# A change to a kernel

A Trainium2 kernel in raw Bass. Each change is traced through the code before it is run; then its result is given, and at the end why.

## The inputs

From the reference program:

~~~python
kernel_name = 'mk_adj_ffn_d1_adj_r2_9a0968'
~~~

The reference program's inputs, by name, type and shape:

~~~text
x: float32 [512, 128]
adj: int32 [512, 512]
L0_gnn_h_neigh: float32 [512, 128]
L0_gnn_Wq: float32 [128, 128]
L0_gnn_bq: float32 [128]
L0_gnn_Wk: float32 [128, 128]
L0_gnn_bk: float32 [128]
L0_gnn_Wv: float32 [128, 128]
L0_gnn_bv: float32 [128]
L0_gnn_Wo: float32 [128, 128]
L0_gnn_bo: float32 [128]
L0_gnn_E: float32 [2, 128]
L0_ffn_w1s: float32 [255, 128]
L0_ffn_b1s: float32 [255]
L0_ffn_w2s: float32 [255, 128, 128]
L0_ffn_b2s: float32 [255, 128]
~~~

## The kernel

This version passes the check below. Parts that the changes do not touch are left out, as marked.

~~~python
from contextlib import ExitStack
import concourse.bass as bass
from concourse import mybir
F32 = mybir.dt.float32
I32 = mybir.dt.int32
F16 = mybir.dt.float16
BF16 = mybir.dt.bfloat16
AX_X = mybir.AxisListType.X
ALU = mybir.AluOpType
ACT = mybir.ActivationFunctionType
P = 128
N_TOK = 512
N_NEIGH = 512
D = 128
HEADS = 8
DH = D // HEADS
TILES = N_TOK // P
# ... lines 18 to 20 left out
LEVELS = DEPTH + 1
NODES = 2 ** LEVELS - 1
NODES_PAD = 2 ** LEVELS
LEAVES = 2 ** DEPTH
LEAF0 = LEAVES - 1
EPS = 1e-5
MASKED = 1e9
SCALE = float(DH) ** -0.5
RING = 4
# ... lines 30 to 44 stand in the diff
NORMALISED = (19, 27, 32)
V_COLS = 32
TINY = 1e-30
WARM_UP = 12
FILLERS = (10, 5, 5)
PARTS = 3
# ... lines 51 to 54 left out
SPLIT_AT = 3 * (NODES_PAD // W2_PARTS)
Q_SLICES = ((0, P), (P, N_TOK))
TILE_SLICES = tuple((lo // P, hi // P) for lo, hi in Q_SLICES)
GROUPS = ((0, 2), (2, 4))
WQ, WK, WV, WO = 0, SIDE, 2 * SIDE, 2 * SIDE + 1
BQ, BK, EDGE = 0, SIDE, 2 * SIDE
BIASES = 2 * D + NODES
BV, BO, B1 = 0, D, 2 * D
# ... lines 63 to 90 stand in the diff
    with ExitStack() as ctx:
        def sb(name, shape, dt=F32):
            return ctx.enter_context(nc.sbuf_tensor(name, shape, dt))
        def ps(name):
            return ctx.enter_context(nc.psum_tensor(name, [P, 512], F32))
        def sem(name):
            return ctx.enter_context(nc.semaphore(name))
        def view(tensor, lo, size, dt, pattern, **dims):
            return tensor.rearrange("p a n -> p (a n)").bitcast(dt)[:, lo:lo + size].rearrange(pattern, **dims)
        w2 = sb("w2", [P, NODES_PAD, D])
# ... lines 101 to 110 left out
        row_sb = sb("row_sb", [P, BIASES])
        w1_sb = sb("w1_sb", [P, NODES])
# ... lines 113 to 115 left out
        ones_row = sb("ones_row", [1, P])
        before = sb("before", [P, P], F16)
        count_row = sb("count_row", [P, N_TOK], F16)
        tile_row = sb("tile_row", [P, TILES + 1])
        node_col = sb("node_col", [P, 2], F16)
# ... lines 121 to 128 left out
        h_sb, o_sb = (row_pair[:, i, :].rearrange("p (t d) -> p t d", d=D) for i in range(2))
        h_t = sb("h_t", [P, N_TOK])
        early = sb("early", [P, SUMS + 1, TILES * D])
# ... lines 132 to 136 left out
        o_t = sb("o_t", [P, N_TOK])
        x1 = sb("x1", [P, TILES, D])
        h_p = sb("h_p", [P, TILES, 2, D], F16)
        sides = sb("sides", [P, TILES, LEAVES, 2], F16)
        token_path = sb("token_path", [P, TILES, NODES_PAD + 2], F16)
# ... lines 142 to 148 stand in the diff
        pos = sb("pos", [P, TILES])
# ... lines 150 to 156 stand in the diff
        counts_sb = sb("counts_sb", [P, 2, TILES + 1])
        entries = sb("entries", [1, TILES], I32)
        token_s = sb("token_s", [P, TILES], I32)
        k_st = view(early[:], 0, 2 * SIDE * N_NEIGH, BF16, "p (i g n) -> p i g n", i=2, g=SIDE)
        q_st = view(early[:], 2 * SIDE * N_NEIGH, 3 * SIDE * N_TOK, BF16, "p (i g n) -> p i g n", i=3, g=SIDE)
        spare = w2[:, SPLIT_AT:, :]
# ... lines 163 to 174 left out
        perm = view(prob[:], 0, TILES * N_TOK, F16, "p (t s) -> p t s", s=N_TOK)
        chosen = view(prob[:], TILES * N_TOK, 2 * TILES * NODES_PAD, F16, "p (c k) -> p c k", c=2)
        nodes = row_room[0:1, :].bitcast(I32)
        prod = prob_t[:].rearrange("p a n -> p (a n)").rearrange("p (t n) -> p t n", n=NODES_PAD)
        coef_t = prod.rearrange("p t n -> p (t n)").rearrange("p (c n) -> p c n", c=2)
        place_l = o_t[:].rearrange("p (t n) -> p t n", n=LEAVES)
        hs_t = msg
        acc = view(early[:], 0, (SUMS + 1) * TILES * D, F32, "p (j t d) -> p j t d", t=TILES, d=D)
        result = x1
        s_ps = ctx.enter_context(nc.psum_tensor("s_ps", [P, 4, 512], F32))
        score_ps = [s_ps[:, i, :] for i in range(RING)]
        turn_ps = [ps(f"turn_ps{i}") for i in range(2)]
        aux_ps = ps("aux_ps")
        misc_ps = ps("misc_ps")
        o_ps = [b[:, 0:2 * P] for b in (aux_ps, misc_ps)]
        back_ps = [b[:, 2 * P:4 * P].rearrange("p (h c) -> p h c", c=V_COLS) for b in (aux_ps, misc_ps)]
        product_ps = [s_ps[:, j, 0:D] for j in range(HALF)] + [
            b[:, 0:D] for b in (turn_ps[0], turn_ps[1], aux_ps, misc_ps)]
        x_in, adj_in, w_in, neigh_in = sem("x_in"), sem("adj_in"), sem("w_in"), sem("neigh_in")
        col_in, row_in, b2_zero, b2_in, w1_in = (
            sem("col_in"), sem("row_in"), sem("b2_zero"), sem("b2_in"), sem("w1_in"))
        w2_in = [sem(f"w2_in{i}") for i in range(W2_PARTS)]
        consts, consts2, msg_ready, mask_ready = sem("consts"), sem("consts2"), sem("msg_ready"), sem("mask_ready")
        veps_ready, rstd_ready, h_ready, ht_ready = (
            sem("veps_ready"), sem("rstd_ready"), sem("h_ready"), sem("ht_ready"))
        x_biased, v_ready, v_done, h_turned, idle_ready = (
            sem("x_biased"), sem("v_ready"), sem("v_done"), sem("h_turned"), sem("idle_ready"))
        v_room = sem("v_room")
        lane_ready, sides_ready, bq_ready = sem("lane_ready"), sem("sides_ready"), sem("bq_ready")
        k_done = sem("k_done")
        k_moved, k_first, k_second, k_third = (
            [sem(f"{what}{g}") for g in range(SIDE)] for what in ("k_moved", "k_first", "k_second", "k_third"))
        q_done, q_moved, q_first, q_second, q_mixed, q_third = (
            [sem(f"{what}{i}") for i in range(len(Q_SLICES))]
            for what in ("q_done", "q_moved", "q_first", "q_second", "q_mixed", "q_third"))
        scored, masked, exped, turned, summed = (
            sem("scored"), sem("masked"), sem("exped"), sem("turned"), sem("summed"))
        moved = [sem(f"moved{i}") for i in range(2)]
        o_out, o_back, o_scaled, o_moved = sem("o_out"), sem("o_back"), sem("o_scaled"), sem("o_moved")
        vstep = sem("vstep")
        o_turned, ot_ready, projected, x1_ready = (
            sem("o_turned"), sem("ot_ready"), sem("projected"), sem("x1_ready"))
        h_split, node_scored, path_ready, leaves_counted, leaf_count_ready = (
            sem("h_split"), sem("node_scored"), sem("path_ready"), sem("leaves_counted"),
            sem("leaf_count_ready"))
# ... lines 220 to 228 stand in the diff
            sem("listed"), sem("lists_ready"))
        picked_ready, weighted, picked_split, weight_sorted, coef_ready, coef_turned, coef_t_ready = (
            sem("picked_ready"), sem("weighted"), sem("picked_split"), sem("weight_sorted"), sem("coef_ready"),
            sem("coef_turned"), sem("coef_t_ready"))
        prod_ready, deep_picked = sem("prod_ready"), sem("deep_picked")
        lengths_ready = sem("lengths_ready")
        biased, bias_moved, acc_zero, zero_ready = (
            sem("biased"), sem("bias_moved"), sem("acc_zero"), sem("zero_ready"))
        multiplied = [sem(f"multiplied{j}") for j in range(STEP)]
        added = [sem(f"added{i}") for i in range(len(DVE_BANKS))]
        scaled = [sem(f"scaled{i}") for i in range(len(ACT_BANKS))]
        pooled = [sem(f"pooled{i}") for i in range(len(ACT_BANKS) // POOL_SUMS)]
# ... lines 241 to 252 stand in the diff
        block = ctx.enter_context(nc.Block())
        @block.sync
        def _(sp):
            sp.dma_start(x_sb[:], x.rearrange("(t p) d -> p t d", p=P)).then_inc(x_in, 16)
            sp.dma_start(msg[:], neigh_t).then_inc(neigh_in, 16)
            sp.dma_start(adj_sb, adj.rearrange("(t p) n -> p t n", p=P)).then_inc(adj_in, 16)
            sp.wait_ge(b2_zero, 1)
            sp.dma_start(b2_sb[:, 0, :], b2[0:P, :]).then_inc(b2_in, 16)
            sp.dma_start(b2_sb[0:NODES - P, 1, :], b2[P:NODES, :]).then_inc(b2_in, 16)
            sp.wait_ge(adj_in, 16)
            sp.wait_ge(w1_in, 16)
            per = NODES_PAD // W2_PARTS
            for i in range(W2_PARTS):
                n0, n1 = i * per, min((i + 1) * per, NODES)
                if n0 == SPLIT_AT:
# ... lines 268 to 273 stand in the diff
            nc.gpsimd.memset(mhalf[:], -0.5).then_inc(consts, 1)
            pool.wait_ge(consts, 1)
            nc.gpsimd.affine_select(out=ident[:], in_=ident[:], compare_op=ALU.not_equal, fill=1.0,
                                    base=0, pattern=[[-1, P]], channel_multiplier=1).then_inc(consts, 1)
            nc.gpsimd.iota(lane[:], [[1, 1]], base=0, channel_multiplier=1).then_inc(lane_ready, 1)
# ... lines 279 to 284 left out
            for i, (t0, t1) in enumerate(TILE_SLICES):
# ... lines 286 to 289 left out
            nc.gpsimd.memset(w2[:, NODES:NODES_PAD, :], 0.0).then_inc(consts2, 1)
            nc.gpsimd.memset(token_path[:], 0.0).then_inc(consts2, 1)
            nc.gpsimd.memset(before[:], 1.0).then_inc(consts2, 1)
            pool.wait_ge(consts2, 4)
            nc.gpsimd.memset(path[:, :, 0:1], 1.0).then_inc(consts2, 1)
            nc.gpsimd.affine_select(out=before[:], in_=before[:], compare_op=ALU.is_gt, fill=0.0,
                                    base=0, pattern=[[1, P]], channel_multiplier=-1).then_inc(consts2, 1)
            nc.gpsimd.iota(count_row[:], [[1, N_TOK]], base=0, channel_multiplier=0,
# ... lines 298 to 304 stand in the diff
            nc.gpsimd.memset(ones_row[:], 1.0).then_inc(consts2, 1)
            pool.wait_ge(row_in, 16)
            pool.wait_ge(h_ready, 2)
            nc.gpsimd.tensor_tensor(x_sb[:], x_sb[:], row_sb[:, BO:BO + D].unsqueeze(1).to_broadcast([P, TILES, D]),
                                    ALU.add).then_inc(x_biased, 1)
            for i, (t0, t1) in enumerate(GROUPS):
                pool.wait_ge(veps_ready, 3 + i)
# ... lines 312 to 367 stand in the diff
            act.dma_start(col_sb[:], cols).then_inc(col_in, 16)
            act.dma_start(w_sb[:], w_t.rearrange("p (m o) -> p m o", o=D)).then_inc(w_in, 16)
            act.preload_act_table(ACT.Exp)
            act.dma_start(row_sb[:], rows.to_broadcast([P, BIASES])).then_inc(row_in, 16)
            act.dma_start(w1_sb[:], w1_t).then_inc(w1_in, 16)
            def keys(g):
                act.wait_ge(k_done, g + 1)
                nc.scalar.activation(k_0[:, g, :], score_ps[g], ACT.Identity, bias=col_sb[:, BK + g:BK + g + 1]
                                     ).then_inc(k_moved[g], 1)
                nc.scalar.activation(k_f[:, g, :], score_ps[g], ACT.Identity, bias=col_sb[:, BK + g:BK + g + 1]
                                     ).then_inc(k_moved[g], 1)
            def key_second(g):
                act.wait_ge(k_first[g], 2)
                nc.scalar.activation(k_1[:, g, :], k_r[:, g, :], ACT.Copy).then_inc(k_second[g], 1)
# ... lines 382 to 386 left out
            def query_first(i):
                lo, hi = Q_SLICES[i]
                act.wait_ge(q_moved[i], SIDE)
                nc.scalar.activation(q_st[:, 0, :, lo:hi], q_f[:, :, lo:hi], ACT.Copy).then_inc(q_first[i], 1)
# ... lines 391 to 402 left out
            for u in range(UNITS + LAG):
                v = u - LAG
                if v >= 0 and v % 2 == 0:
# ... lines 406 to 408 left out
                    nc.scalar.activation(slots[v % SLOTS], turn_ps[0][:], ACT.Copy).then_inc(moved[0], 1)
                if u < UNITS:
                    t, h = divmod(u, HEADS)
                    act.wait_ge(masked, u + 1)
                    nc.scalar.activation(prob[:, u % RING, :], prob[:, u % RING, :], ACT.Exp,
                                         bias=negmax[:, t, h:h + 1], scale=-1.0).then_inc(exped, 1)
# ... lines 415 to 424 left out
            for i, (t0, t1) in enumerate(GROUPS):
                act.wait_ge(o_turned, i + 1)
                nc.scalar.activation(o_t[:, t0 * P:t1 * P], turn_ps[i][:, t0 * P:t1 * P], ACT.Copy
                                     ).then_inc(ot_ready, 1)
            for i, (t0, t1) in enumerate(GROUPS):
                act.wait_ge(h_turned, 3 + i)
                nc.scalar.activation(h_t[:, t0 * P:t1 * P], turn_ps[i][:, t0 * P:t1 * P], ACT.Copy
                                     ).then_inc(ht_ready, 1)
            act.preload_act_table(ACT.Gelu)
            for i in range(len(ACT_BANKS)):
# ... lines 435 to 441 stand in the diff
            for l, room in ((DEPTH, x_sb), (DEPTH - 1, h_sb)):
                n = 2 ** l
                for t in range(TILES):
                    nc.scalar.activation(room[:, t, 0:n], prod[:, t, n - 1:2 * n - 1], ACT.Copy,
# ... lines 446 to 448 left out
            nc.scalar.activation(picked[:], picked[:], ACT.Abs).then_inc(weighted, 1)
            act.wait_ge(weighted, 1)
            nc.scalar.activation(picked[:], picked[:], ACT.Gelu).then_inc(weighted, 1)
            act.wait_ge(path_sorted, 1)
# ... lines 453 to 494 stand in the diff
                for _ in range(n):
                    nc.tensor.matmul(s_ps[:, 3, :], ones_h[:], count_row[:], start=True, stop=True)
            def transposes(bank, src, done, t0=0, t1=TILES):
                for t in range(t0, t1):
                    last = nc.tensor.transpose(bank[:, t * P:(t + 1) * P], src[:, t, :], ident[:])
                last.then_inc(done, 1)
# ... lines 501 to 503 left out
            def queries(i, g, bank):
                lo, hi = Q_SLICES[i]
                nc.tensor.matmul(bank, w_sb[:, WQ + g, :], h_t[:, lo:hi], start=True, stop=True
# ... lines 507 to 520 left out
            for m in range(NT):
                last = nc.tensor.matmul(aux_ps[:, m * D:(m + 1) * D], msg[:, m * P:(m + 1) * P],
# ... lines 523 to 613 left out
            pe.wait_ge(o_moved, GROUPS[0][1])
# ... lines 615 to 621 left out
            for i, (t0, t1) in enumerate(GROUPS):
                pe.wait_ge(ot_ready, i + 1)
                for t in range(t0, t1):
                    last = nc.tensor.matmul((misc_ps, aux_ps)[i][:, t * D:(t + 1) * D], o_t[:, t * P:(t + 1) * P],
                                            w_sb[:, WO, :], start=True, stop=True)
                last.then_inc(projected, 1)
            pe.wait_ge(row_in, 16)
            for t in range(TILES):
                nc.tensor.matmul(s_ps[:, t // 2, (t % 2) * NODES_PAD:(t % 2) * NODES_PAD + NODES],
                                 ones_row[:], row_sb[0:1, B1:], start=(t % 2 == 0), stop=False)
            for i, (t0, t1) in enumerate(GROUPS):
                keep_busy((4, 3)[i])
                pe.wait_ge(h_ready, 3 + i)
                transposes(turn_ps[i], h_sb, h_turned, t0, t1)
            pe.wait_ge(w1_in, 16)
            for i, (t0, t1) in enumerate(GROUPS):
                pe.wait_ge(ht_ready, 3 + i)
                for t in range(t0, t1):
# ... lines 640 to 646 stand in the diff
                                        start=(t == 0), stop=(t == TILES - 1))
            last.then_inc(leaves_counted, 1)
            keep_busy(1)
            pe.wait_ge(leaf_count_ready, 1)
            for t in range(TILES):
                dst = turn_ps[0][:, t * LEAVES:(t + 1) * LEAVES]
                nc.tensor.matmul(dst, leaf_count[:], before[:], start=True, stop=False)
                for other in range(t):
                    nc.tensor.matmul(dst, ones_h[:], path[:, other, LEAF0:NODES], start=False, stop=False)
                last = nc.tensor.matmul(dst, before[:], path[:, t, LEAF0:NODES], start=False, stop=True)
            last.then_inc(placed, 1)
            def by_order(dst, s, values, stop=True):
                n = len(values(0))
                for t in range(TILES):
                    for i, value in enumerate(values(t)):
                        last = nc.tensor.matmul(dst, perm[:, t, s * P:(s + 1) * P], value,
                                                start=(t == 0 and i == 0), stop=(t == TILES - 1 and i == n - 1))
                return last
            keep_busy(5)
            pe.wait_ge(pos_ready, 1)
# ... lines 667 to 673 stand in the diff
            nc.tensor.matmul(misc_ps[:, 0:TILES], before[:], active_h[:, 0, :], start=True, stop=True)
            nc.tensor.matmul(misc_ps[:, TILES:2 * TILES], ones_h[:], active_h[:, 0, :], start=True, stop=False)
            nc.tensor.matmul(misc_ps[:, TILES:2 * TILES], before[:], active_h[:, 1, :], start=False, stop=True)
            for c in range(2):
                last = nc.tensor.matmul(misc_ps[0:1, 2 * TILES:3 * TILES], ones_h[:, 0:1], active_h[:, c, :],
                                        start=(c == 0), stop=(c == 1))
            last.then_inc(ranked, 1)
            pe.wait_ge(perm_ready, 1)
            for s in range(TILES):
# ... lines 683 to 749 stand in the diff
            def then(ins):
                steps[0] += 1
                ins.then_inc(vstep, 1)
                dve.wait_ge(vstep, steps[0])
            def statistics(src, t0=0, t1=TILES):
                for t in range(t0, t1):
                    ins = nc.vector.bn_stats(stats[:, t, :], src[:, t, :])
                then(ins)
                for t in range(t0, t1):
                    ins = nc.vector.bn_aggr(mv[:, t, :], stats[:, t, :])
                then(ins)
                nc.vector.tensor_scalar(veps[:, t0:t1], mv[:, t0:t1, 1], EPS, None, ALU.add).then_inc(veps_ready, 1)
            def normalise(src, nth, t0=0, t1=TILES):
                dve.wait_ge(rstd_ready, nth)
                for t in range(t0, t1):
                    ins = nc.vector.tensor_scalar(h_sb[:, t, :], src[:, t, :], mv[:, t, 0:1],
                                                  rstd[:, t:t + 1], ALU.subtract, ALU.mult)
                ins.then_inc(h_ready, 1)
            def split(src, parts, done, at=0):
                for i in range(len(parts)):
                    nc.vector.tensor_copy(parts[i], src).then_inc(done, 1)
                    at += 1
                    if i < len(parts) - 1:
                        dve.wait_ge(done, at)
                        nc.vector.tensor_tensor(src, src, parts[i], ALU.subtract).then_inc(done, 1)
# ... lines 775 to 909 left out
            for l in range(DEPTH):
                n, at = 2 ** l, 2 ** l - 1
                child = path[:, :, 2 * at + 1:2 * at + 1 + 2 * n].rearrange("p t (n c) -> p t n c", c=2)
                ins = nc.vector.tensor_tensor(child, sides[:, :, at:at + n, :], path[:, :, at:at + n].unsqueeze(3
# ... lines 914 to 920 left out
            nc.vector.tensor_tensor(prod[:, :, 0:NODES], node_scores[:, :, 0:NODES], path[:, :, 0:NODES],
                                    ALU.mult).then_inc(prod_ready, 1)
            dve.wait_ge(placed, 1)
            for t in range(TILES):
                ins = nc.vector.tensor_tensor_reduce(out=place_l[:, t, :], in0=turn_ps[0][:, t * LEAVES:(t + 1) * LEAVES],
# ... lines 926 to 931 left out
            for t in range(TILES):
                ins = nc.vector.tensor_scalar(perm[:, t, :], count_row[:], pos[:, t:t + 1], None, ALU.is_equal)
            ins.then_inc(perm_ready, 1)
            dve.wait_ge(counted, 1)
            counts = aux_ps[:, 0:2 * (TILES + 1)].rearrange("p (c t) -> p c t", c=2)
            nc.vector.tensor_copy(counts_sb[:], counts).then_inc(counts_moved, 1)
# ... lines 938 to 940 left out
            then(nc.vector.tensor_tensor(active[:].rearrange("p (c t) -> p c t", c=2), counts_sb[:, :, 0:TILES],
                                         counts_sb[:, :, 1:], ALU.is_gt))
            dve.wait_ge(prod_ready, 1)
            for l in range(DEPTH - 1):
                ins = nc.vector.tensor_reduce(picked[:, :, l], prod[:, :, 2 ** l - 1:2 ** (l + 1) - 1], AX_X, ALU.add)
            ins.then_inc(picked_ready, 1)
            dve.wait_ge(ranked, 1)
# ... lines 948 to 959 stand in the diff
            nc.vector.tensor_reduce(weight_s[:], parts, AX_X, ALU.add).then_inc(weights_added, 1)
            dve.wait_ge(weights_added, 1)
            dve.wait_ge(path_s_ready, 1)
            for l in (DEPTH, *range(DEPTH)):
                n = 2 ** l
                ins = nc.vector.tensor_tensor(coef[:, :, n - 1:2 * n - 1], path_s[:, :, n - 1:2 * n - 1],
                                              weight_s[:, :, l:l + 1].to_broadcast([P, TILES, n]), ALU.mult)
                if l == DEPTH:
                    ins.then_inc(coef_ready, 1)
# ... lines 969 to 1000 stand in the diff
    import concourse.bacc as bacc
    from concourse.bass_utils import run_bass_kernel_spmd as run
    g = {k: np.asarray(v) for k, v in inputs.items()}
    twice = np.repeat(np.arange(HEADS).reshape(HEADS, 1, 1) * DH + np.arange(DH), 2, axis=1).reshape(-1)
    wq, wk = g["L0_gnn_Wq"][twice], g["L0_gnn_Wk"][twice]
    bq, bk = (g[name][twice].reshape(SIDE, P) for name in ("L0_gnn_bq", "L0_gnn_bk"))
    laid = {
# ... lines 1008 to 1010 left out
        "w_t": np.concatenate([wq.T, wk.T, g["L0_gnn_Wv"].T, g["L0_gnn_Wo"].T], axis=1),
        "cols": np.stack([*bq, *bk, g["L0_gnn_E"][1], g["L0_gnn_E"][0]], axis=1),
# ... lines 1013 to 1025 left out
    result = run(nc, [arrays], core_ids=[0])
    return result.results[0]["out_x"]
~~~

## The check

Each version is built for the chip and then run in the instruction-level simulator with its race detector on. The run must end, and the outputs must be finite and agree with the reference within bounds. A version can fail by a data race, a semaphore race, a deadlock, NaN or inf, wrong values, a read of memory that it has not written, or a refusal by the build. The simulator fills memory that was never written with NaN and refuses most reads of bytes that still belong to an earlier tile.

## Change 1, to the kernel above

~~~diff
--- before.py
+++ after.py
@@ -30,15 +30,17 @@
 W2_PARTS = 4
 HALF = 4
 STEP = 2 * HALF
+HALVES = 1
+TURN = HALVES * STEP
 DVE_BANKS = (1, 3, 5, 7)
 ACT_BANKS = (0, 2, 4, 6)
-DVE_SUMS = len(DVE_BANKS)
+DVE_SUMS = 2
 POOL_SUMS = 2
 SUMS = DVE_SUMS + POOL_SUMS
 LISTED_AT = [(DVE_BANKS + ACT_BANKS).index(j) for j in range(STEP)]
 BIAS_BANK = 4
-STORED_AFTER = ((), (0, 1), (2,), (3,))
-TURNED_IN = (4, 6)
+BIASED_AFTER = ((0, 2), (2, 4))
+TURNED_IN = (0, 2)
 LAG = 2
 QUAD = 4
 SLOTS = 2 * QUAD
@@ -63,28 +65,37 @@
 def entry_registers(engine, name, n):
     return [engine.alloc_register(f"{name}{i}") for i in range(n)]
 def own_entries(nc, engine, entry, nodes, at, first):
-    at = nc.s_assert_within(at + first, first, TILES * NODES_PAD - STEP + first,
-                            skip_runtime_bounds_check_because="at is a multiple of STEP inside the lists")
+    if not isinstance(at, int):
+        at = nc.s_assert_within(at, 0, TILES * NODES_PAD - STEP,
+                                skip_runtime_bounds_check_because="at is a multiple of STEP inside the lists")
+    at = at + first
     engine.reg_load(entry, nodes[0:1, bass.ds(at, len(entry))])
 def node_at(engine, entry, i):
     return engine.snap(entry[i], min_val=0, max_val=NODES * D) // D
 def list_entries(nc, engine, nodes, at):
-    at = nc.s_assert_within(at, 0, TILES * NODES_PAD - STEP,
-                            skip_runtime_bounds_check_because="at is a multiple of STEP inside the lists")
+    if not isinstance(at, int):
+        at = nc.s_assert_within(at, 0, TILES * NODES_PAD - STEP,
+                                skip_runtime_bounds_check_because="at is a multiple of STEP inside the lists")
     _, found = nc.values_load_multi_w_load_instructions(
         nodes[0:1, bass.ds(at, STEP)], engines=(engine,), min_val=0, max_val=NODES * D,
         skip_runtime_bounds_check_because="entries are D times node numbers, D times NODES past the list's end")
     return found
 def list_lengths(nc, engine, entries):
     _, lengths = nc.values_load_multi_w_load_instructions(
-        entries[0:1, 0:TILES], engines=(engine,), min_val=STEP, max_val=NODES_PAD)
+        entries[0:1, 0:TILES], engines=(engine,), min_val=TURN, max_val=NODES_PAD,
+        skip_runtime_bounds_check_because="lengths are counts of nodes turned up to at least one turn")
     return lengths
-def tile_turns(eng, lengths, turn, after):
+def tile_turns(eng, lengths, turn, begun, after):
+    def whole_turn(s, e, at):
+        for half in range(HALVES):
+            turn(s, half, e + half * STEP, at + half * STEP)
     start = STEP
+    whole_turn(0, STEP, 0)
+    begun()
     for s in range(TILES):
-        end = eng.snap(lengths[s] + start)
-        with eng.Fori(start, end, STEP) as e:
-            turn(s, e, e - start + s * NODES_PAD)
+        end = eng.snap((lengths[s] & (2 * NODES_PAD - TURN)) + start)
+        with eng.Fori(start + TURN if s == 0 else start, end, TURN) as e:
+            whole_turn(s, e, e - start + s * NODES_PAD)
         after(s, end)
         start = end
 def gnn_ffn_kernel(nc, x, adj, neigh_t, w_t, cols, rows, w1_t, w2_t, b2, out):
@@ -142,7 +153,8 @@
         token_path_s = sb("token_path_s", [P, TILES, NODES_PAD + 2], F16)
         path, path_s = (rows[:, :, 1:NODES_PAD + 1] for rows in (token_path, token_path_s))
         picked = sb("picked", [P, TILES, LEVELS])
-        x1_p = sb("x1_p", [P, TILES, PARTS, D], BF16)
+        root_sb = sb("root_sb", [P, TILES, D])
+        root_w = sb("root_w", [P, TILES])
         picked_p = sb("picked_p", [P, TILES, PARTS, LEVELS], BF16)
         weight_s = sb("weight_s", [P, TILES, LEVELS])
         leaf_count = sb("leaf_count", [P, P], F16)
@@ -150,7 +162,7 @@
         from_tile = sb("from_tile", [P, TILES, TILES + 1], F16)
         coef = sb("coef", [P, TILES, NODES_PAD])
         turned_up = sb("turned_up", [1, TILES], I32)
-        scaled_sb = sb("scaled_sb", [P, len(ACT_BANKS), D])
+        scaled_sb = sb("scaled_sb", [P, HALVES * len(ACT_BANKS), D])
         active_h = sb("active_h", [P, 2, TILES], F16)
         active = sb("active", [P, 2 * TILES])
         rank = sb("rank", [P, 2 * TILES])
@@ -220,9 +232,9 @@
         placed, perm_ready, path_sorted, path_s_ready, h_sorted, hs_ready = (
             sem("placed"), sem("perm_ready"), sem("path_sorted"), sem("path_s_ready"), sem("h_sorted"),
             sem("hs_ready"))
-        x1_split, x1_sorted, x1_moved = sem("x1_split"), sem("x1_sorted"), sem("x1_moved")
-        rank_ready, half_chosen, weights_added = sem("rank_ready"), sem("half_chosen"), sem("weights_added")
-        halved, result_ready = sem("halved"), sem("result_ready")
+        root_scored, root_weighed, root_scaled, root_added, x1_out = (
+            sem("root_scored"), sem("root_weighed"), sem("root_scaled"), sem("root_added"), sem("x1_out"))
+        rank_ready, weights_added, result_ready = sem("rank_ready"), sem("weights_added"), sem("result_ready")
         pos_ready, counts_moved, tokens_moved = sem("pos_ready"), sem("counts_moved"), sem("tokens_moved")
         counted, active_ready, ranked, chosen_ready, listed, lists_ready = (
             sem("counted"), sem("active_ready"), sem("ranked"), sem("chosen_ready"),
@@ -241,12 +253,14 @@
         tile_done, stored = sem("tile_done"), sem("stored")
         def emptied(j):
             return added[DVE_BANKS.index(j)] if j in DVE_BANKS else scaled[ACT_BANKS.index(j)]
-        def choose(engine, c, s0, s1):
+        def below_root(c):
+            return slice(2 + c * P, 2 + (c + 1) * P)
+        def choose(c, s0, s1):
             for s in range(s0, s1):
                 i = c * TILES + s
-                ins = engine.tensor_scalar(chosen[:, c, s * NODES_PAD:(s + 1) * NODES_PAD],
-                                           count_row[:, 0:NODES_PAD], rank[:, i:i + 1],
-                                           active[:, i:i + 1], ALU.is_equal, ALU.mult)
+                ins = nc.vector.tensor_scalar(chosen[:, c, s * NODES_PAD:(s + 1) * NODES_PAD],
+                                              count_row[:, 0:NODES_PAD], rank[:, i:i + 1],
+                                              active[:, i:i + 1], ALU.is_equal, ALU.mult)
             return ins
         def moved_before(u):
             return (u + 1) // 2, u // 2
@@ -268,6 +282,8 @@
                     sp.wait_ge(summed, UNITS // QUAD)
                 sp.dma_start(w2[:, n0:n1, :], w2_t[:, n0 * D:n1 * D].rearrange("p (n o) -> p n o", o=D)
                              ).then_inc(w2_in[i], 16)
+            sp.wait_ge(root_added, 1)
+            sp.dma_start(out.rearrange("(t p) d -> p t d", p=P), x1[:]).then_inc(x1_out, 16)
         @block.gpsimd
         def _(pool):
             nc.gpsimd.memset(ident[:], 0.0).then_inc(consts, 1)
@@ -298,7 +314,7 @@
                            allow_small_or_imprecise_dtypes=True).then_inc(consts2, 1)
             nc.gpsimd.iota(tile_row[:], [[P, TILES + 1]], base=0, channel_multiplier=0,
                            allow_small_or_imprecise_dtypes=True).then_inc(consts2, 1)
-            nc.gpsimd.iota(node_col[:], [[P, 2]], base=-NODES, channel_multiplier=1,
+            nc.gpsimd.iota(node_col[:], [[P, 2]], base=1 - NODES, channel_multiplier=1,
                            allow_small_or_imprecise_dtypes=True).then_inc(consts2, 1)
             nc.gpsimd.iota(token_path[:, :, 0], [[P, TILES]], base=0, channel_multiplier=1,
                            allow_small_or_imprecise_dtypes=True).then_inc(consts2, 1)
@@ -312,56 +328,49 @@
                 nc.gpsimd.tensor_tensor(rstd[:, t0:t1], veps[:, t0:t1], mhalf[:, t0:t1], ALU.pow
                                         ).then_inc(rstd_ready, 1)
             for i in range(len(pooled)):
-                pool.sem_inc(pooled[i], STEP)
-            pool.wait_ge(x1_ready, len(GROUPS))
-            pool.wait_ge(projected, len(GROUPS))
-            for i in range(PARTS):
-                nc.gpsimd.tensor_copy(x1_p[:, :, i, :], (o_sb if i else x1)[:]).then_inc(x1_split, 1)
-                if i < PARTS - 1:
-                    pool.wait_ge(x1_split, 2 * i + 1)
-                    nc.gpsimd.tensor_tensor(o_sb[:], (o_sb if i else x1)[:], x1_p[:, :, i, :], ALU.subtract
-                                            ).then_inc(x1_split, 1)
-                    pool.wait_ge(x1_split, 2 * i + 2)
-            pool.wait_ge(rank_ready, 1)
-            for c in range(2):
-                choose(nc.gpsimd, c, *GROUPS[1]).then_inc(half_chosen, 1)
+                pool.sem_inc(pooled[i], HALVES * STEP)
             pool.wait_ge(lengths_ready, 1)
             lengths = list_lengths(nc, pool.engine, entries)
-            pool.wait_ge(acc_zero, SUMS - 1)
             pool.wait_ge(tokens_moved, 1)
-            def add_scaled(s, e, at):
+            pool.wait_ge(acc_zero, SUMS)
+            pool.wait_ge(root_scaled, TILES)
+            pool.wait_ge(x1_ready, len(GROUPS))
+            pool.wait_ge(coef_ready, 2)
+            nc.gpsimd.tensor_tensor(x1[:], x1[:], root_sb[:], ALU.add).then_inc(root_added, 1)
+            def add_scaled(s, half, e, at):
                 for i in range(len(pooled)):
                     pool.wait_ge(scaled[2 * i], e + STEP)
                     pool.wait_ge(scaled[2 * i + 1], e + STEP)
-                    pool.wait_ge(pooled[1 - i], e if i == 0 else e + STEP)
+                    pool.wait_ge(pooled[1 - i], e + (HALVES - 1 + i) * STEP)
                     mine = acc[:, DVE_SUMS:SUMS, s, :]
-                    nc.gpsimd.tensor_tensor(mine, mine, scaled_sb[:, 2 * i:2 * i + 2, :], ALU.add
+                    slot = half * len(ACT_BANKS) + 2 * i
+                    nc.gpsimd.tensor_tensor(mine, mine, scaled_sb[:, slot:slot + 2, :], ALU.add
                                             ).then_inc(pooled[i], STEP)
             def store(s, end):
                 if s < TILES - 1:
-                    for i in range(len(pooled)):
-                        pool.wait_ge(pooled[i], end)
-                    pool.wait_ge(halved, s + 1)
+                    pool.wait_ge(pooled[1], end + (HALVES - 1) * STEP)
+                    for i in range(DVE_SUMS, len(DVE_BANKS)):
+                        pool.wait_ge(added[i], end)
                     mine = acc[:, DVE_SUMS:SUMS, s, :]
-                    nc.gpsimd.tensor_tensor(mine, mine, acc[:, 0:POOL_SUMS, s, :], ALU.add).then_inc(result_ready, 1)
+                    nc.gpsimd.tensor_tensor(mine, mine, acc[:, 0:DVE_SUMS, s, :], ALU.add).then_inc(result_ready, 1)
                     pool.wait_ge(result_ready, 2 * s + 1)
+                    if s == 0:
+                        pool.wait_ge(x1_out, 16)
                     nc.gpsimd.tensor_tensor(result[:, s, :], acc[:, DVE_SUMS, s, :], acc[:, DVE_SUMS + 1, s, :], ALU.add
                                             ).then_inc(result_ready, 1)
                     pool.wait_ge(result_ready, 2 * s + 2)
-                    if s == 1:
-                        pool.wait_ge(bias_moved, 1)
-                        t0, t1 = GROUPS[0]
-                        nc.gpsimd.tensor_tensor(result[:, t0:t1], result[:, t0:t1], acc[:, SUMS, t0:t1], ALU.add
+                    if s < len(BIASED_AFTER):
+                        pool.wait_ge(bias_moved, s + 1)
+                    if s == 0:
+                        nc.gpsimd.tensor_tensor(result[:, s, :], result[:, s, :], acc[:, SUMS, s, :], ALU.add
                                                 ).then_inc(tile_done, 1)
                         pool.wait_ge(tile_done, 1)
                 else:
                     pool.wait_ge(tile_done, 2)
-                for tile in STORED_AFTER[s]:
-                    store_tile(tile)
-            def store_tile(s):
                 nc.gpsimd.indirect_dma_start(out=out, out_offset=bass.IndirectOffsetOnAxis(
-                    ap=token_s[:, s:s + 1], axis=0), in_=result[:, s, :], in_offset=None).then_inc(stored, 16)
-            tile_turns(nc.gpsimd, lengths, add_scaled, store)
+                    ap=token_s[:, s:s + 1], axis=0), in_=result[:, s, :], in_offset=None, compute_op=ALU.add
+                                             ).then_inc(stored, 16)
+            tile_turns(nc.gpsimd, lengths, add_scaled, lambda: None, store)
             pool.wait_ge(stored, 16 * TILES)
         @block.scalar
         def _(act):
@@ -435,7 +444,16 @@
                 act.sem_inc(scaled[i], STEP)
             act.wait_ge(zero_ready, 1)
             act.wait_ge(summed, UNITS // QUAD)
-            for j in range(1, SUMS):
+            act.wait_ge(root_scored, 1)
+            nc.scalar.activation(root_w[:], misc_ps[:, 0:TILES], ACT.Abs).then_inc(root_weighed, 1)
+            act.wait_ge(root_weighed, 1)
+            nc.scalar.activation(root_w[:], root_w[:], ACT.Gelu).then_inc(root_weighed, 1)
+            act.wait_ge(root_weighed, 2)
+            act.wait_ge(root_scored, 2)
+            for t in range(TILES):
+                nc.scalar.activation(root_sb[:, t, :], turn_ps[1][:, t * P:(t + 1) * P], ACT.Copy,
+                                     scale=root_w[:, t:t + 1]).then_inc(root_scaled, 1)
+            for j in range(SUMS):
                 nc.scalar.activation(acc[:, j], zero_col[:].unsqueeze(2).to_broadcast([P, TILES, D]), ACT.Copy
                                      ).then_inc(acc_zero, 1)
             act.wait_ge(prod_ready, 1)
@@ -453,42 +471,42 @@
             sorted_rows = s_ps[:, 2:4, :].rearrange("p b (s n) -> p (b s) n", n=NODES_PAD)
             nc.scalar.activation(token_s[:], sorted_rows[:, :, 0], ACT.Copy).then_inc(tokens_moved, 1)
             nc.scalar.activation(token_path_s[:, :, 0:NODES_PAD], sorted_rows, ACT.Copy).then_inc(path_s_ready, 1)
-            act.wait_ge(h_sorted, 1)
-            nc.scalar.activation(hs_t[:], turn_ps[1][:], ACT.Copy).then_inc(hs_ready, 1)
-            act.wait_ge(lengths_ready, 1)
-            lengths = list_lengths(nc, act.engine, entries)
-            for half in range(2):
+            def move_list(half):
                 act.wait_ge(listed, half + 1)
                 nc.scalar.activation(nodes[:, half * 512:(half + 1) * 512], s_ps[0:1, half, :], ACT.Copy,
                                      bias=float(NODES * D), scale=float(D)).then_inc(lists_ready, 1)
-            act.wait_ge(x1_sorted, 1)
-            nc.scalar.activation(acc[:, 0], turn_ps[0][:].rearrange("p (t d) -> p t d", d=D), ACT.Copy
-                                 ).then_inc(x1_moved, 1)
+            move_list(0)
+            act.wait_ge(h_sorted, 1)
+            nc.scalar.activation(hs_t[:], turn_ps[1][:], ACT.Copy).then_inc(hs_ready, 1)
+            move_list(1)
+            act.wait_ge(lengths_ready, 1)
+            lengths = list_lengths(nc, act.engine, entries)
             act.wait_ge(coef_ready, 2)
-            act.wait_ge(acc_zero, SUMS - 1)
-            act.wait_ge(lists_ready, 2)
+            act.wait_ge(lists_ready, 1)
             entry = entry_registers(nc.scalar, "entry_act", len(ACT_BANKS))
-            def scale(s, e, at):
+            def scale(s, half, e, at):
                 own_entries(nc, nc.scalar, entry, nodes, at, len(DVE_BANKS))
                 for i, j in enumerate(ACT_BANKS):
                     act.wait_ge(multiplied[j], e)
                     act.wait_ge(pooled[i // POOL_SUMS], e)
-                    nc.scalar.activation(scaled_sb[:, i, :], product_ps[j], ACT.Copy,
+                    nc.scalar.activation(scaled_sb[:, half * len(ACT_BANKS) + i, :], product_ps[j], ACT.Copy,
                                          scale=coef[:, s, bass.ds(node_at(nc.scalar, entry, i), 1)]
                                          ).then_inc(scaled[i], STEP)
+            def move_turned():
+                for c, j in enumerate(TURNED_IN):
+                    act.wait_ge(coef_turned, c + 1)
+                    nc.scalar.activation(coef_t[:, c, :], s_ps[:, j, :], ACT.Copy).then_inc(coef_t_ready, 1)
             def move_biases(s, end):
-                if s == 0:
-                    for c in range(2):
-                        act.wait_ge(coef_turned, c + 1)
-                        nc.scalar.activation(coef_t[:, c, :], (turn_ps[0], aux_ps)[c][:], ACT.Copy
-                                             ).then_inc(coef_t_ready, 1)
-                if s == 1:
-                    act.wait_ge(biased, 1)
-                    for slot, (t0, t1) in zip((SUMS, DVE_SUMS), GROUPS):
-                        ins = nc.scalar.activation(acc[:, slot, t0:t1], turn_ps[0][:, t0 * D:t1 * D].rearrange(
-                            "p (t d) -> p t d", d=D), ACT.Copy)
-                    ins.then_inc(bias_moved, 1)
-            tile_turns(nc.scalar, lengths, scale, move_biases)
+                if s < len(BIASED_AFTER):
+                    act.wait_ge(biased, s + 1)
+                    t0, t1 = BIASED_AFTER[s]
+                    bias = s_ps[:, BIAS_BANK, :] if BIAS_BANK < HALF else turn_ps[BIAS_BANK - HALF]
+                    bias = bias[:].rearrange("p (t d) -> p t d", d=D)
+                    if s == 0:
+                        nc.scalar.activation(acc[:, SUMS, 0], bias[:, 0], ACT.Copy)
+                        t0 = 1
+                    nc.scalar.activation(acc[:, DVE_SUMS, t0:t1], bias[:, t0:t1], ACT.Copy).then_inc(bias_moved, 1)
+            tile_turns(nc.scalar, lengths, scale, move_turned, move_biases)
         @block.tensor
         def _(pe):
             def keep_busy(n):
@@ -640,7 +658,17 @@
                     last = nc.tensor.matmul(s_ps[:, i, (t - t0) * NODES_PAD:(t - t0) * NODES_PAD + NODES],
                                             h_t[:, t * P:(t + 1) * P], w1_sb[:], start=False, stop=(t == t1 - 1))
                 last.then_inc(node_scored, 1)
-            keep_busy(13)
+            for t in range(TILES):
+                nc.tensor.matmul(misc_ps[:, t:t + 1], ones_row[:], row_sb[0:1, B1:B1 + 1], start=True, stop=False)
+                last = nc.tensor.matmul(misc_ps[:, t:t + 1], h_t[:, t * P:(t + 1) * P], w1_sb[:, 0:1],
+                                        start=False, stop=True)
+            last.then_inc(root_scored, 1)
+            pe.wait_ge(w2_in[0], 16)
+            for t in range(TILES):
+                last = nc.tensor.matmul(turn_ps[1][:, t * P:(t + 1) * P], h_t[:, t * P:(t + 1) * P], w2[:, 0, :],
+                                        start=True, stop=True)
+            last.then_inc(root_scored, 1)
+            keep_busy(9)
             pe.wait_ge(path_ready, 1)
             for t in range(TILES):
                 last = nc.tensor.matmul(aux_ps[:, 0:1], path[:, t, LEAF0:NODES], ones_h[:, 0:1],
@@ -667,7 +695,7 @@
             for c in range(2):
                 for t in range(TILES):
                     last = nc.tensor.matmul(aux_ps[:, c * (TILES + 1):(c + 1) * (TILES + 1)],
-                                            path[:, t, c * P:(c + 1) * P], from_tile[:, t, :],
+                                            token_path[:, t, below_root(c)], from_tile[:, t, :],
                                             start=(t == 0), stop=(t == TILES - 1))
             last.then_inc(counted, 1)
             pe.wait_ge(active_ready, 1)
@@ -683,67 +711,70 @@
                 last = by_order(s_ps[:, 2 + s // 2, (s % 2) * NODES_PAD:(s % 2 + 1) * NODES_PAD], s,
                                 lambda t: [token_path[:, t, 0:NODES_PAD]])
             last.then_inc(path_sorted, 1)
+            def lists(half):
+                pe.wait_ge(chosen_ready, 2 * (half + 1))
+                for c in range(2):
+                    last = nc.tensor.matmul(s_ps[0:1, half, :], node_col[:, c:c + 1],
+                                            chosen[:, c, half * 512:(half + 1) * 512],
+                                            start=(c == 0), stop=(c == 1))
+                last.then_inc(listed, 1)
+            def sorted_h(t0, t1):
+                for t in range(t0, t1):
+                    for i in range(2):
+                        last = nc.tensor.matmul(turn_ps[1][:], h_p[:, t, i, :], perm[:, t, :],
+                                                start=(t == 0 and i == 0), stop=(t == TILES - 1 and i == 1))
+                return last
+            lists(0)
+            pe.wait_ge(h_split, 2)
+            pe.wait_ge(root_scaled, TILES)
+            sorted_h(*GROUPS[0])
             pe.wait_ge(picked_split, 2 * PARTS - 1)
             pe.wait_ge(counts_moved, 1)
             for s in range(TILES):
                 last = by_order(aux_ps[:, s * PARTS * LEVELS:(s + 1) * PARTS * LEVELS], s,
                                 lambda t: [picked_p[:, t].rearrange("p i l -> p (i l)")])
             last.then_inc(weight_sorted, 1)
-            pe.wait_ge(h_split, 2)
-            for t in range(TILES):
-                for i in range(2):
-                    last = nc.tensor.matmul(turn_ps[1][:], h_p[:, t, i, :], perm[:, t, :],
-                                            start=(t == 0 and i == 0), stop=(t == TILES - 1 and i == 1))
-            last.then_inc(h_sorted, 1)
-            for half, ready in enumerate((chosen_ready, half_chosen)):
-                pe.wait_ge(ready, 2)
-                for c in range(2):
-                    last = nc.tensor.matmul(s_ps[0:1, half, :], node_col[:, c:c + 1],
-                                            chosen[:, c, half * 512:(half + 1) * 512],
-                                            start=(c == 0), stop=(c == 1))
-                last.then_inc(listed, 1)
-            pe.wait_ge(x1_split, 2 * PARTS - 1)
-            for s in range(TILES):
-                last = by_order(turn_ps[0][:, s * D:(s + 1) * D], s, lambda t: [x1_p[:, t, i, :] for i in range(PARTS)])
-            last.then_inc(x1_sorted, 1)
+            sorted_h(*GROUPS[1]).then_inc(h_sorted, 1)
+            lists(1)
             for i in range(W2_PARTS):
                 pe.wait_ge(w2_in[i], 16)
             pe.wait_ge(b2_in, 32)
-            pe.wait_ge(path_s_ready, 1)
-            pe.wait_ge(hs_ready, 1)
             pe.wait_ge(lengths_ready, 1)
             lengths = list_lengths(nc, pe.engine, entries)
+            pe.wait_ge(path_s_ready, 1)
+            pe.wait_ge(weights_added, 1)
             pe.wait_ge(lists_ready, 2)
-            pe.wait_ge(weights_added, 1)
-            pe.wait_ge(x1_moved, 1)
             w2_flat = w2[:].rearrange("p n o -> p (n o)")
-            def products(s, e, at):
+            def products(s, half, e, at):
                 found = list_entries(nc, pe.engine, nodes, at)
+                if isinstance(e, int) and half == 0:
+                    pe.wait_ge(hs_ready, 1)
                 for j in range(STEP):
                     pe.wait_ge(emptied(j), e)
-                    if s == 1 and j in TURNED_IN:
+                    if s == 0 and not isinstance(e, int) and half == 0 and j in TURNED_IN:
                         pe.wait_ge(coef_t_ready, 1 + TURNED_IN.index(j))
-                    if s == 2 and j == BIAS_BANK:
-                        pe.wait_ge(bias_moved, 1)
+                    if half == 0 and j == BIAS_BANK and 1 <= s <= len(BIASED_AFTER):
+                        pe.wait_ge(bias_moved, s)
                     nc.tensor.matmul(product_ps[j], hs_t[:, s * P:(s + 1) * P],
                                      w2_flat[:, bass.ds(found[LISTED_AT[j]], D)], start=True, stop=True
                                      ).then_inc(multiplied[j], STEP)
+            def turn_coefs():
+                pe.wait_ge(coef_ready, 2)
+                for c, j in enumerate(TURNED_IN):
+                    pe.wait_ge(emptied(j), TURN + STEP)
+                    transposes(s_ps[:, j, :], coef[:, :, c * P:(c + 1) * P], coef_turned)
             def biases(s, end):
-                if s == 0:
-                    pe.wait_ge(coef_ready, 2)
-                    for c, j in enumerate(TURNED_IN):
-                        pe.wait_ge(emptied(j), end)
-                        transposes((turn_ps[0], aux_ps)[c], coef[:, :, c * P:(c + 1) * P], coef_turned)
-                if s == 1:
+                if s < len(BIASED_AFTER):
                     pe.wait_ge(coef_t_ready, 2)
                     pe.wait_ge(emptied(BIAS_BANK), end)
-                    for tile in range(TILES):
+                    bias = s_ps[:, BIAS_BANK, :] if BIAS_BANK < HALF else turn_ps[BIAS_BANK - HALF]
+                    for tile in range(*BIASED_AFTER[s]):
                         for c in range(2):
-                            last = nc.tensor.matmul(turn_ps[0][:, tile * D:(tile + 1) * D],
+                            last = nc.tensor.matmul(bias[:, tile * D:(tile + 1) * D],
                                                     coef_t[:, c, tile * P:(tile + 1) * P], b2_sb[:, c, :],
                                                     start=(c == 0), stop=(c == 1))
                     last.then_inc(biased, 1)
-            tile_turns(nc.tensor, lengths, products, biases)
+            tile_turns(nc.tensor, lengths, products, turn_coefs, biases)
         @block.vector
         def _(dve):
             steps = [0]
@@ -948,12 +979,16 @@
             nc.vector.tensor_copy(rank[:], misc_ps[:, 0:2 * TILES]).then_inc(rank_ready, 1)
             dve.wait_ge(rank_ready, 1)
             for c in range(2):
-                choose(nc.vector, c, *GROUPS[0]).then_inc(chosen_ready, 1)
+                choose(c, *GROUPS[0]).then_inc(chosen_ready, 1)
             dve.wait_ge(weighted, 2)
             split(picked[:], [picked_p[:, :, i, :] for i in range(PARTS)], picked_split)
+            for c in range(2):
+                choose(c, *GROUPS[1]).then_inc(chosen_ready, 1)
             length = misc_ps[0:1, 2 * TILES:3 * TILES]
-            then(nc.vector.tensor_scalar(turned_up[:], length, STEP - 1.0, None, ALU.add))
-            nc.vector.tensor_scalar(entries[:], turned_up[:], -STEP, None, ALU.bitwise_and).then_inc(lengths_ready, 1)
+            nc.vector.tensor_scalar(turned_up[:, 0:1], length[:, 0:1], TURN - 1.0, 2.0 * TURN, ALU.add, ALU.max)
+            then(nc.vector.tensor_scalar(turned_up[:, 1:TILES], length[:, 1:TILES], TURN - 1.0, float(TURN),
+                                         ALU.add, ALU.max))
+            nc.vector.tensor_scalar(entries[:], turned_up[:], -TURN, None, ALU.bitwise_and).then_inc(lengths_ready, 1)
             nc.vector.memset(coef[:, :, NODES:NODES_PAD], 0.0)
             dve.wait_ge(weight_sorted, 1)
             parts = aux_ps[:, 0:TILES * PARTS * LEVELS].rearrange("p (s i l) -> p s l i", i=PARTS, l=LEVELS)
@@ -969,32 +1004,32 @@
             ins.then_inc(coef_ready, 1)
             dve.wait_ge(lengths_ready, 1)
             lengths = list_lengths(nc, dve.engine, entries)
+            dve.wait_ge(acc_zero, SUMS)
+            dve.wait_ge(lists_ready, 1)
             dve.wait_ge(coef_ready, 2)
-            dve.wait_ge(x1_moved, 1)
-            dve.wait_ge(acc_zero, SUMS - 1)
-            dve.wait_ge(lists_ready, 2)
             entry = entry_registers(nc.vector, "entry_dve", len(DVE_BANKS))
-            def add_up(s, e, at):
+            def add_up(s, half, e, at):
                 own_entries(nc, nc.vector, entry, nodes, at, 0)
                 for i, j in enumerate(DVE_BANKS):
                     dve.wait_ge(multiplied[j], e)
-                    mine = acc[:, i, s, :]
+                    if i < DVE_SUMS:
+                        dve.wait_ge(added[i + DVE_SUMS], e)
+                    else:
+                        dve.wait_ge(added[i - DVE_SUMS], e + STEP)
+                    mine = acc[:, i % DVE_SUMS, s, :]
                     nc.vector.scalar_tensor_tensor(
                         out=mine, in0=product_ps[j], scalar=coef[:, s, bass.ds(node_at(nc.vector, entry, i), 1)],
                         in1=mine, op0=ALU.mult, op1=ALU.add).then_inc(added[i], STEP)
             def sum_up(s, end):
-                for i in range(len(DVE_BANKS)):
-                    dve.wait_ge(added[i], end)
-                mine = acc[:, 0:POOL_SUMS, s, :]
-                nc.vector.tensor_tensor(mine, mine, acc[:, POOL_SUMS:DVE_SUMS, s, :], ALU.add).then_inc(halved, 1)
                 if s == TILES - 1:
-                    dve.wait_ge(halved, TILES)
-                    for i in range(len(pooled)):
-                        dve.wait_ge(pooled[i], end)
+                    for i in range(DVE_SUMS, len(DVE_BANKS)):
+                        dve.wait_ge(added[i], end)
+                    dve.wait_ge(pooled[1], end + (HALVES - 1) * STEP)
+                    mine = acc[:, 0:DVE_SUMS, s, :]
                     then(nc.vector.tensor_tensor(mine, mine, acc[:, DVE_SUMS:SUMS, s, :], ALU.add))
                     nc.vector.tensor_tensor(result[:, s, :], acc[:, 0, s, :], acc[:, 1, s, :], ALU.add
                                             ).then_inc(tile_done, 1)
-            tile_turns(nc.vector, lengths, add_up, sum_up)
+            tile_turns(nc.vector, lengths, add_up, lambda: None, sum_up)
 _INS = ("x", "adj", "neigh_t", "w_t", "cols", "rows", "w1_t", "w2_t", "b2")
 def kernel(**inputs):
     import numpy as np
~~~

### Trace

1. Hunks in order.
- Constants: HALVES=1, TURN=8, DVE_SUMS=2 (SUMS 6→4), BIASED_AFTER, TURNED_IN=(0,2).
- Loop helpers: integer `at`, a peeled first turn, `begun`, masked lengths.
- Tensors: `x1_p` goes; `root_sb` and `root_w` come; `scaled_sb` keeps its size at HALVES=1.
- Semaphores: five `root_*`/`x1_out` come; `x1_*`, `half_chosen`, `halved` go. `below_root` comes, and `choose` becomes Vector only.
- SP: stores `x1` to `out`. Pool: new node_col base, root add, changed waits, accumulating scatter.
- ACT: root score and scale, zeroing of slots 0..3, reordered list moves, bias moves.
- PE: root scores in `misc_ps[:, 0:4]`, root products in `turn_ps[1]`, `token_path` slice, reordered lists, coefficient turn in s_ps banks 0 and 2.
- DVE: choose for both groups, lengths with max, two accumulators.

2. Space and views: does `early` still hold its views? SIDE is 2, since `twice` gives 256 columns. k_st takes 2·2·512=2048 bf16 and q_st 3·2·512=3072, together 5120 bf16 = 10240 B. `early` is 5·512·4 = 10240 B, so both fit exactly. Lines 132-136 are left out, so any other view there is unseen.

3. Root exclusion. `below_root(1)` is columns 130..257 of the 258-wide token_path. Path column k is token column k+1, so c=0 covers nodes 1..128 and c=1 covers 129..256. Columns 256 and 257 are zero from `memset(token_path[:], 0.0)`. The value for channel p is p+1-255, and times D plus 255·D gives (p+1)·D. The base agrees.

4. Lengths. Tile 0: max(len+7, 16) & -8 is at least 16. The others are at least 8, and at most 254+7=261→256. The mask is 512-8=504, which keeps 256. Peeled turn e=8, at=0; Fori runs from 16 to end=8+len≥24, so at least one trip. For length 16, e=16 and at=8. Padded entries name node 255, where w2 and coef are both zero.

5. Semaphores in the turns. At e=8 PE waits `emptied(j)`≥8, met by the initial 8, and multiplied becomes 8. ACT waits multiplied≥8 and pooled≥8 (initial 8); scaled becomes 16. Pool i=0 waits scaled≥16 and pooled[1]≥8; i=1 waits pooled[0]≥16. Both reach 16. DVE i=0,1 wait added[2,3]≥8, while i=2,3 wait added[0,1]≥16, which guards the shared accumulators. At e=16 each rises by 8. At the end all read `end`, as `store` and `sum_up` ask.

6. Coefficient turn: can it deadlock? PE waits scaled[0]≥16, then scaled[1]≥16, both set by ACT's first turn, which needs only the first eight products. ACT then waits coef_turned 1 and 2. PE's second turn waits coef_t_ready at j=0 and 2. No cycle exists. The bank contents are guarded by those waits.

7. Bias. After tile 0 PE writes turn_ps[0] columns 0..255 once bank 4 is emptied. ACT puts tile 0 in slot 4 and tile 1 in slot 2, and Pool waits bias_moved 1 before tile 1. After tile 1, tiles 2 and 3 go to slot 2 under bias_moved 2. For s = 1 and 2, PE's tile s product at bank 4 waits bias_moved s. ACT lost its acc_zero wait. Its e=16 turn waits pooled≥16, which Pool raises only after `pool.wait_ge(acc_zero, SUMS)`, so the zeroes come first.

8. nodes: ACT and DVE wait only lists_ready 1. Second-half entries are read only in tile 2. By then each has waited on multiplied, and PE passed lists_ready 2 before it.

9. Output. Pool adds root_sb into x1 after root_scaled 4, x1_ready 2 and coef_ready 2. SP stores it after root_added. Pool's first write of `result` waits x1_out 16. DVE's tile 3 write follows pooled[1]≥end, behind that wait in Pool's program. The scatter accumulates from Pool; the Trainium skill's DMA page puts accumulation on SWDGE and wants unique rows, and each token occurs once. The earlier write of `out` has its completion awaited.

10. turn_ps[1]: root products are read by ACT in `nc.scalar.activation(root_sb[:, t, :], turn_ps[1]...`. PE's next write there is `sorted_h(*GROUPS[0])`, behind `pe.wait_ge(root_scaled, TILES)`. That bank is guarded. PE's write of the root products follows ht_ready 4, so ACT's copy is finished.

11. misc_ps: does the same hold? PE writes root scores to columns 0..3 and increments root_scored. ACT reads them in `nc.scalar.activation(root_w[:], misc_ps[:, 0:TILES], ACT.Abs).then_inc(root_weighed, 1)`. PE's next write to the same bytes is `nc.tensor.matmul(misc_ps[:, 0:TILES], before[:], active_h[:, 0, :], start=True, stop=True)`. PE's waits between are w2_in[0], path_ready, leaf_count_ready, pos_ready, active_ready. None is root_weighed or root_scaled; the root_scaled wait comes only after `lists(0)`, later than this matmul.

12. Can one of those waits carry the order through another engine? ACT's increments after the Abs are root_weighed, root_scaled, acc_zero, whatever lines 446-448 add, then weighted and later ones. PE signals leaves_counted and placed to the path phase. DVE's printed waits before `ranked` are placed, counted, prod_ready and its own steps; it waits weighted and acc_zero only after `rank_ready`. Pool has no part there: after rstd it waits lengths_ready. ACT itself may still be in `zero_ready`/`summed` or the Abs while PE and DVE advance. Lines 775-909, 914-920, 926-931 and 938-940 are left out. They predate the root semaphores, so they cannot wait on root_weighed or root_scaled.

13. The printed graph therefore leaves ACT's read of misc_ps and PE's rank write unordered. The PSUM page warns that TensorE writing a bank while ScalarE reads it raises a collision, and asks for a semaphore by bank. In time the read probably comes long before, but nothing enforces it.

14. Remaining places. s_ps banks 0 and 1 are freed by lists_ready 2, banks 2 and 3 by path_s_ready, aux_ps by weights_added, misc_ps by lengths_ready, and turn_ps[1] by hs_ready in the integer turn. `root_w` has its waits 1 and 2 around the in-place Gelu. Matmul shapes [1,128]×[1,1] and [128,128]×[128,1] are legal. Each root column opens and closes its group before the next start, so cleared bits do no harm.

15. Weighing: arithmetic, counts and stores hold. The one open fault is the misc_ps write after read between PE and ACT, present in the dependency graph on every schedule unless an unseen older wait covers it. A race report at that pair is the forecast.

Verdict before the run: it fails with a data race (chance of passing: 37 in 100).

### Result

The version failed with a data race.

~~~text
PsumBankConflict: PSUM bank conflict (core 0): PE WRITE(misc_ps) and the earlier Activation READ(misc_ps) both use PSUM bank 7, partitions 0-31, and nothing orders them: the earlier instruction is Activation instruction #73 and engine PE is only synchronized with Activation instructions through #72.
Prior Instruction I-430 : ACT Activation wait:S[root_scored]>=1 out=[dt.float32@root_w_set:[[4, 128], [1, 4]]] in=[dt.float32@misc_ps_set:[[512, 128], [1, 4]], 0, 1, 0] func=ActivationFunctionType.Abs  update:S[root_weighed]++1
Current Instruction I-1466 :  PE Matmult wait:S[active_ready]>=1 out=[dt.float32@misc_ps_set:[[512, 128], [1, 4]]] in=[dt.float16@active_h_set:[[8, 128], [1, 4]], dt.float16@before_set:[[128, 128], [1, 128]]] start_tensor_calc=True stop_tensor_calc=True tile_size=(128, 128) tile_position=(0, 0) 
~~~

## Trying a fix

Steps 11 to 13 found this fault. I-430 is ACT's Abs reading `misc_ps[:, 0:TILES]`, Activation #73; I-1466 is PE's rank matmul into bank 7. PE is synchronized only through #72. PE must wait for `root_weighed` 1, which the Abs itself increments.

~~~diff
--- before.py
+++ after.py
@@ -700,4 +700,5 @@
             last.then_inc(counted, 1)
             pe.wait_ge(active_ready, 1)
+            pe.wait_ge(root_weighed, 1)
             nc.tensor.matmul(misc_ps[:, 0:TILES], before[:], active_h[:, 0, :], start=True, stop=True)
             nc.tensor.matmul(misc_ps[:, TILES:2 * TILES], ones_h[:], active_h[:, 0, :], start=True, stop=False)
~~~

The Abs completes before `root_weighed` reaches 1, so every later `misc_ps` write by PE follows the read. The Gelu's increment comes after ACT's own wait for the first one, so the count is not raced. PE has already supplied `root_scored` 1, and no printed wait closes a cycle. The remaining risk is a later fault that this one hid, in the overlapped lists, the peeled turn or the accumulating scatters. Chance of passing: 74 in 100.

The patched version passed the check.

The run confirms that the `root_weighed` wait removes the conflict and that no other fault stopped the version; the patched version was not run on a chip. The patch cures the fault. It waits for the Abs alone, not for the Gelu or the scaling, and gives up only the unordered overlap of that read with PE's rank matmuls. No printed line needs the same repair. The run tested the hunks together, so it proves none of them alone.

## Why change 1 failed

The deciding rule is in the message and in the Trainium skill's PSUM page: accesses by two engines to one bank and quadrant must be ordered, and a semaphore that counts the access already made supplies that order. Before the change, no printed ACT line read `misc_ps` at this point, so PE needed no such wait.

On a chip nothing enforces the order either. An overlap would raise `PSUM_COLLISION` and mostly give wrong read data, and a write landing first would replace the root scores. Whether the timing ever gets there is not run.

The trace in hindsight. The forecast was right, by the true cause; steps 11 and 12 decided it. The result settles the doubt over the left-out lines, since none of them orders PE after the Abs.

Step 8 has one slip: the second half of `nodes` starts at column 512, so its entries are read in tiles 2 and 3, not "only in tile 2". Its conclusion stands, because the waits it names come before tile 2. Step 5 says that at the end all read `end`; this holds for `scaled`, `pooled` and `added`, while `multiplied`, which is 8 after the turn at e=8, ends at `end - STEP`. Neither `store` nor `sum_up` waits on `multiplied`, so that conclusion stands too.

Step 12 rested partly on left-out lines, and step 2 left other views of `early` open. The patched version's pass supports the other steps in the simulator only.

To carry over. When a change adds an access to a PSUM bank on one engine, find the accesses of the other engines to the same bank and quadrants, reads included, and check that each is ordered against it, directly or through a third engine. For a later access, the wait that covers the new one must stand before it in its engine's program order, not merely somewhere later.
